# A change to a kernel

A Trainium2 kernel in raw Bass. Each change is traced through the code before it is run; then its result is given, and at the end why.

## The inputs

From the reference program:

~~~python
kernel_name = 'mk_flamingo_gated_d2_seqx_r4_0a4cf0'
~~~

The reference program's inputs, by name, type and shape:

~~~text
x: float32 [2, 1024, 256]
ctx_1024: float32 [2, 77, 256]
mask_BxS2_bf0: bool [2, 77]
g_xattn: float32 [2]
g_ffn: float32 [2]
L0_xattn_Wq: float32 [256, 256]
L0_xattn_bq: float32 [256]
L0_xattn_Wk: float32 [256, 256]
L0_xattn_bk: float32 [256]
L0_xattn_Wv: float32 [256, 256]
L0_xattn_bv: float32 [256]
L0_ffn_w_gate: float32 [768, 256]
L0_ffn_w_up: float32 [768, 256]
L0_ffn_w_down: float32 [256, 768]
L1_xattn_Wq: float32 [256, 256]
L1_xattn_bq: float32 [256]
L1_xattn_Wk: float32 [256, 256]
L1_xattn_bk: float32 [256]
L1_xattn_Wv: float32 [256, 256]
L1_xattn_bv: float32 [256]
L1_xattn_Wo: float32 [256, 256]
L1_xattn_bo: float32 [256]
L1_xattn_logit_scale: float32 [16]
L1_xattn_bias_table: float32 [257, 16]
L1_ffn_w_red: float32 [256, 16]
L1_ffn_wg: float32 [8, 16]
L1_ffn_W1: float32 [8, 256, 512]
L1_ffn_b1: float32 [8, 512]
L1_ffn_W2: float32 [8, 512, 256]
L1_ffn_b2: float32 [8, 256]
~~~

## The kernel

This version passes the check below. Parts that the changes do not touch are left out, as marked.

~~~python
import numpy as np
import concourse.bass as bass
from concourse import mybir
from contextlib import ExitStack
F32 = mybir.dt.float32
BF16 = mybir.dt.bfloat16
I16 = mybir.dt.int16
I32 = mybir.dt.int32
U8 = mybir.dt.uint8
ALU = mybir.AluOpType
ACT = mybir.ActivationFunctionType
AX = mybir.AxisListType
ds = bass.ds
P = 128
NB, S, D = 2, 1024, 256
NT = NB * S // P
TB = S // P
KEYS = 77
CH = D // P
H, HD = 16, 16
HK = H * KEYS
HQ = 4
HQK = HQ * KEYS
NQ = H // HQ
VE = 2 * HD
F = 768
FJ = F // P
BLK = 32
QB = 512
NQB = NB * S // QB
# ... lines 31 to 35 left out
MAXD = 128
NEAR = 2
EXT = NEAR * P + KEYS - 1
# ... lines 39 to 46 left out
NEG = -(2.0 ** 126)
# ... lines 48 to 52 left out
class Signals:
    def __init__(self, sem):
# ... lines 55 to 58 left out
        self.ld_l1 = sem("ld_l1")
        self.ld_ext = sem("ld_ext")
        self.ld_near = sem("ld_near")
# ... lines 62 to 85 left out
        self.ext_sb = sem("ext_sb")
# ... lines 87 to 134 left out
        self.p_done = sem("p_done")
        self.tq_p = sem("tq_p")
        self.no_done = sem("no_done")
# ... lines 138 to 145 left out
        self.near_sb = sem("near_sb")
        self.const_sb = sem("const_sb")
# ... lines 148 to 209 left out
    def link(self, ins):
        self.eng.wait_ge(self.sem, self.mark(ins))
# ... lines 212 to 217 left out
def flamingo_kernel(nc, a, out):
    ctx = ExitStack()
    with ctx:
        def sb(name, shape, dt=F32):
            return ctx.enter_context(nc.sbuf_tensor(name, shape, dt))
# ... lines 223 to 227 left out
        ext_d = nc.dram_tensor("bias_by_distance", [H, EXT], F32).ap()
# ... lines 229 to 231 left out
        BIGU = sb("big_u", [P, FJ * NB * S])
        TMP = sb("tmp", [P, 6144])
        FW = sb("ffn_w", [P, 4608])
        GT = BIGG[:, :].rearrange("p (j n) -> p j n", j=FJ)
        UT_ = BIGU[:, :].rearrange("p (j n) -> p j n", j=FJ)
        def part(reg, off, shape, dt=F32):
            n = int(np.prod(shape[1:]))
            words = n if dt in (F32, I32) else n // 2
            v = reg[0:shape[0], off:off + words]
            if dt != F32:
                v = v.bitcast(dt)
            if len(shape) == 3:
                v = v.rearrange("p (a b) -> p a b", a=shape[1])
            if len(shape) == 4:
                v = v.rearrange("p (a b c) -> p a b c", a=shape[1], b=shape[2])
            return v
        ident = sb("ident", [P, P])
        flipb = sb("flipb", [P, P], BF16)
        ones = sb("ones", [P, P])
        onesb = sb("onesb", [P, P], BF16)
        before = sb("before", [P, P], BF16)
        headof = sb("headof", [P, 8])
        expand = sb("expand", [H, D])
# ... lines 255 to 271 left out
        CTX = part(BIGU, 8192, [KEYS, NB, D])
        WK0 = part(BIGU, 0, [P, CH, D])
        WQ0 = part(BIGU, 512, [P, CH, D])
        WV0 = part(BIGU, 1024, [P, CH, D])
        bq0 = sb("bq0", [P, CH])
        bk0 = sb("bk0", [P, CH])
        bv0 = part(BIGU, 8704, [1, D])
        CTXT = part(BIGU, 8960, [P, CH, NB * KEYS])
        WQ0T = part(BIGU, 1536, [P, CH, D])
        K0T = part(BIGU, 2048, [P, CH, NB * KEYS])
        A0 = sb("a0", [P, CH, NB * KEYS])
        V0 = sb("v0", [KEYS, NB, D])
        s0 = part(BIGU, 3072, [P, 4, KEYS])
        R0 = part(BIGU, 3392, [P, NB * KEYS])
        wqm = part(BIGU, 3552, [P, CH])
        y2a = part(BIGU, 4096, [P, 4, D])
        xTa = part(BIGU, 5120, [P, CH, 4 * P])
        pa = part(BIGU, 6144, [P, 4, KEYS])
        pTa = part(BIGU, 6528, [KEYS, 4, P])
        stat = sb("stat", [P, 4, 6])
        stat0 = part(BIGU, 3568, [P, 4, 6])
# ... lines 293 to 298 left out
        WN = part(TMP, 0, [P, 18 * 8, BLK])
# ... lines 300 to 302 left out
        WNI = part(BIGU, 0, [P, 48, BLK])
# ... lines 304 to 314 left out
        ng = part(TMP, 0, [P, 2, HF], I16)
        sig = TMP[:, :].rearrange("p (a b) -> p a b", a=2)[:, :, HF:2 * HF]
        nz = part(TMP, 0, [P, 2, HF], I16)
        nu = part(TMP, HF, [P, 2, HF], I16)
        y3 = part(TMP, 0, [P, 4, D])
# ... lines 320 to 323 left out
        WO1 = sb("wo1", [P, CH, D])
        bq1 = sb("bq1", [P, CH])
        bk1 = sb("bk1", [P, CH])
        bv1 = part(FW, 1536, [1, D])
        CTXLT = part(FW, 1824, [P, CH, NB * KEYS])
        bo1 = sb("bo1", [P, D])
        ls = sb("ls", [H, 1])
        els = sb("els", [H, 1])
        hscale = sb("hscale", [H, 1])
        cscale = sb("cscale", [P, CH])
        keep8 = sb("keep8", [P, NB * KEYS], U8)
        keep = part(FW, 2388, [P, NB * KEYS])
# ... lines 336 to 342 stand in the diff
        rkeep = sb("rkeep", [P, NB])
# ... lines 344 to 355 stand in the diff
        attT = part(BIGG, 11776, [P, 2, D])
        pT = part(BIGU, 8192, [KEYS, 2, H * P])
        oT = part(TMP, 0, [P, 2, NQ * P])
        rd = sb("rd", [P, 2, H])
        mx = sb("mx", [P, 2, HQ])
        WR = part(FW, 1792, [P, CH, G])
        WRT = part(FW, 2132, [G, D])
        wg = sb("wg", [E, G])
        wg2 = sb("wg2", [E, G])
        wgn = sb("wgn", [E, G])
        wss = sb("wss", [E, 3])
        WGNT = sb("wgnT", [G, E])
        GM = sb("gm", [P, CH, 32])
        W1 = part(BIGG, 0, [P, E * CH, HID])
        W2 = part(BIGU, 0, [P, E * HJ, D])
        B1 = part(FW, 0, [P, E * HID])
        B2 = part(TMP, 0, [P, E * D])
        y4 = part(TMP, 4736, [P, 4, D])
        lT = part(BIGG, 11264, [P, 2, P])
        y4T = part(BIGG, 9216, [P, 8, D])
        LG = part(BIGU, 8192, [P, NT, E])
        LX = part(BIGU, 8320, [P, NT, E])
        LM = sb("lm", [P, NT])
        OH = part(BIGU, 8448, [P, NT, E])
        OHB = sb("onehotb", [P, NT, E], BF16)
        CUM = part(BIGU, 8704, [P, NT, E])
# ... lines 382 to 391 left out
        IN_SLOT = part(BIGU, 8832, [P, NT, NS])
        PLACE = part(BIGU, 9216, [P, NT, KINDS * NS], BF16)
        AT_ROW = part(BIGU, 10240, [P, NT, P], BF16)
        KW = KBD[:, :, :].rearrange("p n k -> p (n k)")
# ... lines 396 to 407 left out
        rb = [part(BIGG, 8192, [P, NP + 1, ROW]), part(BIGU, 8192, [P, NP, ROW])]
# ... lines 409 to 414 left out
        NPB = TB // 2
        FAR = NPB - NEAR // 2
        def position(t):
            return t // TB * TB + (t - NEAR) % TB
        def tile_at(p):
            return p // TB * TB + (p + NEAR) % TB
# ... lines 421 to 423 left out
        def _(sp):
# ... lines 425 to 437 left out
            for n, g in enumerate(("g_xattn", "g_ffn")):
                sp.dma_start(gates[:, 2 * n:2 * n + 2], row(a[g]).to_broadcast([P, 2])).then_inc(s.ld_l0, 16)
            for b in range(NB):
                sp.dma_start(X[:, b * TB:(b + 1) * TB, 0:D],
                             a["x"][b].rearrange("(t p) d -> p t d", p=P)).then_inc((s.ld_x, s.ld_x1)[b], 16)
            for n, w in enumerate(("L0_ffn_w_gate", "L0_ffn_w_up")):
                sp.dma_start(WN[:, n * 48:(n + 1) * 48, :].rearrange("p (j q) k -> p j (q k)", j=FJ),
                             a[w].rearrange("(j p) c -> p j c", p=P)).then_inc(s.ld_ffn, 16)
            sp.dma_start(WN[:, 96:144, :].rearrange("p (j q) k -> p j (q k)", j=CH),
                         a["L0_ffn_w_down"].rearrange("(j p) c -> p j c", p=P)).then_inc(s.ld_ffn, 16)
            sp.dma_start(WQ1[:, :, :], chunks(a["L1_xattn_Wq"])).then_inc(s.ld_l1, 16)
            sp.dma_start(WO1[:, :, :], chunks(a["L1_xattn_Wo"])).then_inc(s.ld_l1, 16)
            sp.dma_start(bq1[:, :], column(a["L1_xattn_bq"]), allow_slow_non_contiguous=True).then_inc(s.ld_l1, 16)
            sp.dma_start(bk1[:, :], column(a["L1_xattn_bk"]), allow_slow_non_contiguous=True).then_inc(s.ld_l1, 16)
            sp.dma_start(bo1[:, :], row(a["L1_xattn_bo"]).to_broadcast([P, D])).then_inc(s.ld_l1, 16)
# ... lines 453 to 459 stand in the diff
            sp.dma_start(tabT, a["L1_xattn_bias_table"].rearrange("r h -> h r"), allow_slow_non_contiguous=True).then_inc(s.ld_ext, 16)
            sp.wait_ge(s.ext_sb, 1)
            sp.dma_start(ext_d, ext).then_inc(s.ext_stored, 16)
            sp.wait_ge(s.gu_ps, 2 * FJ * NQB)
            sp.dma_start(CTXL, a["ctx_1024"].rearrange("b k d -> k b d")).then_inc(s.ld_late, 16)
            sp.dma_start(WK1, chunks(a["L1_xattn_Wk"])).then_inc(s.ld_late, 16)
            sp.dma_start(WV1, chunks(a["L1_xattn_Wv"])).then_inc(s.ld_late, 16)
            sp.dma_start(bv1, row(a["L1_xattn_bv"])).then_inc(s.ld_late, 16)
            sp.dma_start(WR, chunks(a["L1_ffn_w_red"])).then_inc(s.ld_late, 16)
# ... lines 469 to 478 stand in the diff
                         a["L1_ffn_W1"].rearrange("e (c p) h -> p e c h", p=P)).then_inc(s.ld_w1, 16)
            sp.dma_start(W2.rearrange("p (e c) h -> p e c h", e=E),
                         a["L1_ffn_W2"].rearrange("e (c p) h -> p e c h", p=P)).then_inc(s.ld_w2, 16)
            sp.wait_ge(s.kbd_sb, 1)
            sp.dma_start(B1, row(a["L1_ffn_b1"].rearrange("e h -> (e h)")).to_broadcast([P, E * HID])).then_inc(s.ld_b1, 16)
            sp.wait_ge(s.x3_done, NT)
            sp.dma_start(B2, row(a["L1_ffn_b2"].rearrange("e h -> (e h)")).to_broadcast([P, E * D])).then_inc(s.ld_b2, 16)
            rows_t = rows_d.rearrange("(t p) c -> p t c", p=P)
            sp.wait_ge(s.ln_row, 1)
            sp.dma_start(rows_t[:, 0:TB, :], X[:, 0:TB, :]).then_inc(s.row_stored0, 16)
            sp.dma_start(rows_t[:, TB + NEAR:NT, :], X[:, TB + NEAR:NT, :]).then_inc(s.row_stored1, 16)
            sp.wait_ge(s.ln_row, 2)
            sp.dma_start(rows_t[:, TB:TB + NEAR, :], X[:, TB:TB + NEAR, :]).then_inc(s.row_stored2, 16)
        @block.gpsimd
        def _(pool):
# ... lines 494 to 498 left out
            pool.tensor_copy(onesb[:, :], ones[:, :])
            c.link(pool.memset(flipb[:, :], 0.0))
            c.link(pool.affine_select(out=flipb[:, :], in_=flipb[:, :], compare_op=ALU.not_equal, fill=1.0,
# ... lines 502 to 515 left out
            c.link(pool.affine_select(out=before[:, :], in_=onesb[:, :], compare_op=ALU.is_gt, fill=0.0,
# ... lines 517 to 531 left out
            def rstds(t, mv_ready, done, per):
                pool.wait_ge(mv_ready, t + 4)
                pool.sem_inc(s.pool_past, 1)
                c.link(pool.tensor_scalar(ve[:, :], mv[:, :, 1], EPS, None, ALU.add))
                pool.tensor_tensor(rstd[:, :], ve[:, :], mhalf[:, 0:4], ALU.pow).then_inc(done, 1)
            def rstds_of(a, b, ready, done, n):
                pool.wait_ge(ready, n)
                c.link(pool.tensor_scalar(ve4[:, a:b], mv4[:, a:b, 1], EPS, None, ALU.add))
                pool.tensor_tensor(rstd4[:, a:b], ve4[:, a:b], mhalf[:, a:b], ALU.pow).then_inc(done, 1)
            def quantised(n, part_):
                b = slice(48 * n, 48 * (n + 1))
                if part_ == 0:
# ... lines 544 to 546 left out
                    pool.tensor_tensor(WNI, WN[:, b, :], wrec[:, b].unsqueeze(2).to_broadcast([P, 48, BLK]),
                                       ALU.mult).then_inc(s.wsteps_sb, 1)
                else:
                    pool.wait_ge(s.wround_sb, n + 1)
                    (pool.tensor_tensor(WN[:, b, :], WNI, wscale[:, b].unsqueeze(2).to_broadcast([P, 48, BLK]),
                                              ALU.mult)).then_inc(s.wq_sb, 1)
            def rstds_a(g):
                rstds_of(4 * g, 4 * g + 4, s.mv_a, s.rstd_a, 4 * g + 4)
            rstds_a(0)
            rstds_a(1)
            for g in range(NT // 4):
                rstds(4 * g, s.mv_b, s.rstd_b, 2)
                if g < 2:
                    rstds_a(g + 2)
                if g == 0:
# ... lines 562 to 583 stand in the diff
            quantised(2, 0)
            quantised(2, 1)
            all_max(MG)
            pool.wait_ge(s.gu_ps, 2 * FJ * NQB)
            pool.tensor_copy(gap, keep8[:, :])
            pool.tensor_scalar(keepv[:, :], keepc8[:, :], -1.0, 1.0, ALU.mult, ALU.add)
            pool.tensor_scalar(keep, keep8[:, :], -1.0, 1.0, ALU.mult, ALU.add).then_inc(s.keep_sb, 1)
            all_max(MZ)
            all_max(MU)
            all_max(MP)
            pool.wait_ge(s.k1_sb, 1)
            K1B = K1T[:, :, :].rearrange("p c (b k) -> p c b k", b=NB)
            for b in range(NB):
                for ci in range(CH):
                    n = (b * CH + ci) * 8
                    last = pool.tensor_tensor(KBD[:, n:n + 8, :],
                                              K1B[:, ci, b, :].unsqueeze(1).to_broadcast([P, 8, KEYS]),
                                              headof[:, :].unsqueeze(2).to_broadcast([P, 8, KEYS]), ALU.mult)
            last.then_inc(s.kbd_sb, 1)
            with pool.Fori(0, NT // 4) as i:
                c.enter(i, 1)
                rstds(4 * i, s.mv_c, s.rstd_c, 1)
            c.leave(NT // 4)
            pool.wait_ge(s.wo_sb, 1)
# ... lines 608 to 621 stand in the diff
            pool.wait_ge(s.coef_sb, 1)
            c.link(pool.tensor_copy(vals[:, :, 2], coef[:, :]))
            c.link(pool.tensor_tensor(rest[:, :], coef[:, :], vals[:, :, 2], ALU.subtract))
            c.link(pool.tensor_copy(vals[:, :, 3], rest[:, :]))
            c.link(pool.tensor_tensor(rest[:, :], rest[:, :], vals[:, :, 3], ALU.subtract))
            pool.tensor_copy(vals[:, :, 4], rest[:, :]).then_inc(s.vals_sb, 1)
            chunk = [n for n, k in enumerate(GATHERS) for _ in range(k)]
            def gather(t):
                pool.indirect_dma_start(rb[t % 2][:, t // 2, :], None, rows_d,
                                        bass.IndirectOffsetOnAxis(gid[:, t:t + 1], 0)).then_inc(s.gathered[chunk[t]], 16)
            def rows_out(t):
                pool.wait_ge(s.res_sb, 2 + t + 1)
                pool.indirect_dma_start(out.rearrange("b s d -> (b s) d"),
                                        bass.IndirectOffsetOnAxis(sid[:, t:t + 1], 0),
# ... lines 636 to 650 left out
        def _(act):
# ... lines 652 to 683 left out
                c.link(act.activation(WNI, WNI, ACT.Copy, bias=MAGIC))
                act.activation(WNI, WNI, ACT.Copy, bias=-MAGIC).then_inc(s.wround_sb, 1)
            xT_out(0)
            weights0(0)
            xT_out(1)
            for g in range(NT // 4):
                weights0T(g)
                if g < NT // 4 - 1:
                    weights0(g + 1)
                if g < NT // 4 - 2:
                    xT_out(g + 2)
                if g == 1:
# ... lines 696 to 702 stand in the diff
            y2T_out(NT // 4 - 1)
            act.sem_inc(s.gu_sb, FJ)
            for q in range(NQB):
                copy(YT[:, :, q * QB:(q + 1) * QB], YT[:, :, q * QB:(q + 1) * QB], s.tq_y, q + 1, s.nq, bias=-MAGIC)
            act.wait_ge(s.pool_consts, 1)
            def gate_out(q, j):
                copy(GT[:, j, q * QB:(q + 1) * QB], pb[j], s.gu_ps, FJ * q + j + 1, s.gu_sb)
            for q in range(NQB):
                if q == 1:
                    rounded(1)
                if q == 2:
                    rounded(2)
                if q == 3:
                    act.activation(warm[:, :], warm[:, :], ACT.Sigmoid)
                for j in range(FJ):
# ... lines 718 to 724 stand in the diff
                c.enter(q, 2)
                for h in range(2):
                    act.wait_ge(s.z_done, 2 * q + h + 1)
                    n3 = ng[:, h, :].rearrange("p (j n) -> p j n", j=3)
                    c.link(act.activation(n3, GT[:, 3 * h:3 * h + 3, ds(q * QB, QB)], ACT.Copy,
                                          scale=sc[:, 13:14]))
                    act.activation(sig[:, h, :], ng[:, h, :], ACT.Sigmoid, scale=sc[:, 12:13]).then_inc(s.sig_done, 1)
                    for j in range(3 * h, 3 * h + 3):
                        copy(UT_[:, j, ds(q * QB, QB)], pb[j], s.gu_ps, FJ * (NQB + q) + j + 1, s.gu_sb)
            c.leave(NQB)
            for g in range(3):
                copy(FW[:, (6 + g) * 512:(7 + g) * 512], pb[g], s.wT_ps, 6 + g + 1, s.wT_sb)
# ... lines 737 to 750 left out
            for b in range(NB):
                copy(V1[:, b * H:(b + 1) * H, 0:HD], pb[5][0:KEYS, b * D:(b + 1) * D].rearrange("p (n d) -> p n d", d=HD),
# ... lines 753 to 755 left out
            def queries(t):
                act.wait_ge(s.q_ps, t + 2)
                for ci in range(CH):
                    ins = act.activation(qT[:, ci, :], pb[4][:, ci * 2 * P:(ci + 1) * 2 * P], ACT.Identity,
                                         bias=bq1[:, ci:ci + 1])
                ins.then_inc(s.q_sb, 2)
            def y3_out(q):
                for u in range(4):
                    o = position(4 * q + u) * P
                    ps = pb[u if q == NQB - 1 else 4 + u]
                    copy(YT[:, :, o:o + P], ps[:, 0:D].rearrange("p (c n) -> p c n", c=CH),
# ... lines 767 to 781 left out
            def pair(t, first=False, last=False):
                for k in range(2 * NQ):
                    if k >= 2:
                        weightsT(t, k - 2)
                    elif not first:
                        weightsT(t - 2, k + 6)
                    if k == 7:
                        heads_out(t, 0)
                        if not last:
                            queries(t + 2)
                    if k == 3 and not first:
                        heads_out(t - 2, 1)
                    e4 = e_[:, k // NQ, (k % NQ) * HQK:(k % NQ + 1) * HQK]
                    act.wait_ge(s.e_sub, NQ * t + k + 1)
                    act.activation(e4, e4, ACT.Exp).then_inc(s.e_exp, 1)
                    if k in (1, 5) and not first:
                        attended(t - 2, k // 4)
            for b in range(NB):
                pair(b * TB, first=b == 0)
                with act.Fori(1, FAR) as i:
                    pair(b * TB + 2 * i)
                pair(b * TB + 2 * FAR, last=b == NB - 1)
# ... lines 804 to 854 left out
        def _(dve):
            c = Chain(dve, s.dve_step)
            def stats(tiles, ready, after=None):
                if after is not None:
                    dve.wait_ge(*after)
                    dve.sem_inc(s.dve_past, 1)
                marks = [c.mark(dve.bn_stats(stat[:, u, :], x)) for u, x in enumerate(tiles)]
                dve.wait_ge(s.dve_step, marks[3])
                dve.sem_inc(s.dve_past, 1)
                for u in range(4):
                    dve.bn_aggr(mv[:, u, :], stat[:, u, :]).then_inc(ready, 1)
            def normalise(u, y, x):
                return dve.tensor_scalar(y, x, mv[:, u, 0:1], rstd[:, u:u + 1], ALU.subtract, ALU.mult)
# ... lines 868 to 879 left out
            def scores0(g):
                b = 4 * g // TB
# ... lines 882 to 885 left out
                for u in range(4):
                    c.mark(dve.scalar_tensor_tensor(s0[:, u, :], pb[2][:, u * KEYS:(u + 1) * KEYS],
                                                    rstd4[:, 4 * g + u:4 * g + u + 1], R0[:, b * KEYS:(b + 1) * KEYS],
                                                    ALU.mult, ALU.add))
# ... lines 890 to 905 left out
            c.link(dve.tensor_reduce(wqm, pb[1].rearrange("p (c n) -> p c n", c=CH), AX.X, ALU.add))
# ... lines 907 to 909 left out
            for ci in range(CH):
                ins = dve.tensor_scalar(K0T[:, ci, :], pb[2][:, ci * NB * KEYS:(ci + 1) * NB * KEYS],
                                        bk0[:, ci:ci + 1], D ** -0.5, ALU.add, ALU.mult)
# ... lines 913 to 917 left out
            for g in range(NT // 4):
# ... lines 919 to 922 left out
                for u in range(4):
                    x = X[:, 4 * g + u, 0:D]
                    dve.wait_ge(s.o0_ps, 4 * g + (2 if u < 2 else 4))
                    dve.scalar_tensor_tensor(x, pb[4 + u // 2][:, u % 2 * D:(u % 2 + 1) * D], rden[:, u:u + 1], x,
                                             ALU.mult, ALU.add).then_inc(s.x1_done, 1)
# ... lines 928 to 934 left out
            def scalar(k, in_, op0, s1, op1=None, s2=None):
                c.link(dve.tensor_scalar(sc[:, k:k + 1], in_, s1, s2, op0, op1 if op1 is not None else ALU.bypass))
            def step_of(k, amax, unit):
                if unit is None:
# ... lines 939 to 952 left out
            for q in range(NQB):
                dve.tensor_scalar(YT[:, :, q * QB:(q + 1) * QB], YT[:, :, q * QB:(q + 1) * QB], sc[:, 11:12], MAGIC,
                                  ALU.mult, ALU.add).then_inc(s.tq_y, 1)
# ... lines 956 to 960 left out
            dve.tensor_reduce(wss[:, 0:1], wg2[:, :], AX.X, ALU.add).then_inc(s.wss_sb, 1)
# ... lines 962 to 975 left out
            dve.sem_inc(s.z_done, 2)
            dve.sem_inc(s.scal_g, 1)
            def half(h):
                return slice(3 * h, 3 * h + 3)
            def rounded(q, h):
                dve.wait_ge(s.sig_done, 2 * q + h + 1)
                return c.mark(dve.tensor_scalar(sig[:, h, :], sig[:, h, :], (U16 - 1) / U16, MAGIC / U16,
                                                ALU.min, ALU.add))
            def gated(q, h, mark):
                dve.wait_ge(s.dve_step, mark)
                dve.scalar_tensor_tensor(GT[:, half(h), ds(q * QB, QB)], sig[:, h, :].rearrange("p (j n) -> p j n", j=3),
                                         MAGIC / U16, ng[:, h, :].rearrange("p (j n) -> p j n", j=3),
                                         ALU.subtract, ALU.mult).then_inc(s.z_done, 1)
# ... lines 989 to 1016 left out
            c.link(dve.tensor_reduce(nkeep[:, :], keep.rearrange("p (b k) -> p b k", b=NB), AX.X, ALU.add))
# ... lines 1018 to 1021 left out
            dve.tensor_copy(V1[:, :, HD].rearrange("k (b h) -> k b h", b=NB),
                            keepv[:, :].unsqueeze(2).to_broadcast([KEYS, NB, H])).then_inc(s.keepv_sb, 1)
            dve.wait_ge(s.ar_sb, MZ)
            dve.sem_inc(s.p_done, 2)
            step_of(14, sc[:, 5:6], sc[:, 12:13])
            dve.sem_inc(s.scal_z, 1)
            dve.wait_ge(s.ar_sb, MU)
            step_of(16, sc[:, 7:8], sc[:, 10:11])
            dve.sem_inc(s.scal_u, 1)
# ... lines 1031 to 1046 left out
            with dve.Fori(0, 2 * NQB) as q:
                b = GT[:, :, ds(q * HB, HB)]
                dve.tensor_scalar(b, b, sc[:, 20:21], MAGIC, ALU.mult, ALU.add).then_inc(s.tq_p, 1)
            dve.wait_ge(s.l1_ps, K1)
            c.link(dve.tensor_copy(cscale[:, :], pb[4][:, 0:CH]))
            for ci in range(CH):
                c.link(dve.tensor_scalar(K1T[:, ci, :], pb[4][:, 2 + ci * NB * KEYS:2 + (ci + 1) * NB * KEYS],
                                         bk1[:, ci:ci + 1], cscale[:, ci:ci + 1], ALU.add, ALU.mult))
            c.link(dve.tensor_tensor(K1T[:, :, :], K1T[:, :, :], keep.unsqueeze(1).to_broadcast([P, CH, NB * KEYS]),
                                     ALU.mult))
            c.link(dve.tensor_reduce(kmean[:, :, :], K1T[:, :, :].rearrange("p c (b k) -> p c b k", b=NB), AX.X, ALU.add))
            c.link(dve.tensor_tensor(kmean[:, :, :], kmean[:, :, :], rkeep[:, :].unsqueeze(1).to_broadcast([P, CH, NB]),
                                     ALU.mult))
            for ci in range(CH):
                c.link(dve.tensor_tensor(fill[:, ci, :].rearrange("p (b k) -> p b k", b=NB),
                                         gap.rearrange("p (b k) -> p b k", b=NB),
                                         kmean[:, ci, :].unsqueeze(2).to_broadcast([P, NB, KEYS]), ALU.mult))
            dve.tensor_tensor(K1T[:, :, :], K1T[:, :, :], fill, ALU.add).then_inc(s.k1_sb, 1)
            scalar(21, sc[:, 19:20], ALU.mult, tg[:, 2:3])
            with dve.Fori(0, NT // 4) as i:
                c.enter(i, 4)
                t = 4 * i
                for u in range(4):
                    dve.wait_ge(s.dn_ps, t + u + 1)
                    dve.scalar_tensor_tensor(rows(t + u), pb[u][:, 0:D], sc[:, 21:22], rows(t + u),
                                             ALU.mult, ALU.add).then_inc(s.x2_done, 1)
# ... lines 1073 to 1078 left out
            def head_out(t, u):
                dve.wait_ge(s.o_ps, t + u + 1)
                o = pb[u][:, 0:H * VE].rearrange("p (h d) -> p h d", d=VE)
                c.link(dve.reciprocal(rd[:, u, :], o[:, :, HD]))
                dve.tensor_tensor(att[:, u, :].rearrange("p (h d) -> p h d", d=HD), o[:, :, 0:HD],
                                  rd[:, u, :].unsqueeze(2).to_broadcast([P, H, HD]), ALU.mult).then_inc(s.att_sb, 1)
            def residual(t, tile, u):
                dve.wait_ge(s.wo_ps, t + u + 1)
                dve.tensor_tensor(rows(tile + u), pb[5][:, 0:D], rows(tile + u), ALU.add).then_inc(s.x3_done, 1)
            def moments(t, tile):
                dve.wait_ge(s.x3_done, t + 2)
                dve.sem_inc(s.dve_past, 1)
                for u in range(2):
                    mk = c.mark(dve.bn_stats(stat[:, u, :], rows(tile + u)))
                dve.wait_ge(s.dve_step, mk)
                dve.sem_inc(s.dve_past, 1)
                for u in range(2):
# ... lines 1096 to 1102 stand in the diff
                        if k in (0, 4):
                            head_out(t - 2, k // 4)
                        if k == 3:
                            dve.wait_ge(s.bo_added, 1)
                        if k in (3, 7):
                            residual(t - 2, before, k // 4)
# ... lines 1109 to 1116 stand in the diff
            per = 2 * NQ + 6
            for b in range(NB):
                pair(b * TB, (b - 1) * TB if b else None)
                with dve.Fori(1, FAR) as i:
# ... lines 1121 to 1127 stand in the diff
            def router_in(a, b):
                for p in range(a, b):
                    t = tile_at(p)
                    dve.wait_ge(s.rstd_d, 1 if p < TB else 2 if p < NT - NEAR else 3)
                    if p >= 4:
                        dve.wait_ge(s.y4T_ps, p - 3)
                    dve.tensor_scalar(y4[:, p % 4, :], X[:, t, 0:D], mv4[:, t, 0:1], rstd4[:, t:t + 1],
                                      ALU.subtract, ALU.mult).then_inc(s.y_d, 1)
            def ln_rows(a, b):
# ... lines 1137 to 1143 stand in the diff
            dve.wait_ge(s.rstd_d, 2)
            ln_rows(0, TB)
            ln_rows(TB + NEAR, NT).then_inc(s.ln_row, 1)
            router_in(4, NT - NEAR)
            dve.wait_ge(s.rstd_d, 3)
            ln_rows(TB, TB + NEAR).then_inc(s.ln_row, 1)
            router_in(NT - NEAR, NT)
            dve.wait_ge(s.lg_ps, NT // 4)
            lg = pb[6][:, 0:NT * 32].rearrange("p (b t e) -> p b t e", b=NB, t=TB)
            LGB = LG.rearrange("p (b t) e -> p b t e", b=NB)
            dve.tensor_copy(LGB[:, :, NEAR:TB, :], lg[:, :, 0:TB - NEAR, 0:E])
            c.link(dve.tensor_copy(LGB[:, :, 0:NEAR, :], lg[:, :, TB - NEAR:TB, 0:E]))
            c.link(dve.tensor_reduce(LM[:, :], LG, AX.X, ALU.max))
            LMB = LM[:, :].unsqueeze(2).to_broadcast([P, NT, E])
            dve.tensor_tensor(LX, LG, LMB, ALU.subtract).then_inc(s.lx_sb, 1)
            c.link(dve.tensor_tensor(OH, LG, LMB, ALU.is_ge))
            c.link(dve.tensor_tensor(OH, OH, rank[:, :].unsqueeze(1).to_broadcast([P, NT, E]), ALU.mult))
# ... lines 1161 to 1164 left out
            c.link(dve.tensor_reduce(LM[:, :], LX, AX.X, ALU.add))
# ... lines 1166 to 1168 left out
            c.link(dve.tensor_reduce(tot[:, :], pb[1][:, 0:NT * E].rearrange("p (t e) -> p e t", e=E), AX.X, ALU.add))
            c.link(dve.tensor_scalar(cnt_i[:, :], tot[:, :], float(P - 1), None, ALU.add))
            c.link(dve.tensor_scalar(cnt_i[:, :], cnt_i[:, :], 7, None, ALU.arith_shift_right))
            c.link(dve.tensor_copy(tiles_e[:, :], cnt_i[:, :]))
            c.link(dve.tensor_tensor(earlier[:, :, :], earlier[:, :, :], tiles_e[:, :].unsqueeze(1).to_broadcast([P, E, E]),
                                     ALU.mult))
            c.link(dve.tensor_reduce(start_e[:, :], earlier[:, :, :], AX.X, ALU.add))
            c.link(dve.tensor_scalar(start128[:, :], start_e[:, :], float(P), None, ALU.mult))
            c.link(dve.tensor_tensor(CUM, pb[0][:, 0:NT * E].rearrange("p (t e) -> p t e", e=E),
                                     start128[:, :].unsqueeze(1).to_broadcast([P, NT, E]), ALU.add))
            c.link(dve.tensor_tensor(CUM, CUM, OH, ALU.mult))
            c.link(dve.tensor_reduce(LM[:, :], CUM, AX.X, ALU.add))
# ... lines 1181 to 1185 left out
            c.link(dve.tensor_tensor(IN_SLOT, nth[:, :].unsqueeze(1).to_broadcast([P, NT, NS]),
                                     quo[:, :].unsqueeze(2).to_broadcast([P, NT, NS]), ALU.is_equal))
            dve.wait_ge(s.vals_sb, 1)
            dve.tensor_tensor(PLACE.rearrange("p t (k n) -> p t k n", k=KINDS),
                              IN_SLOT.unsqueeze(2).to_broadcast([P, NT, KINDS, NS]),
                              vals[:, :, :].unsqueeze(3).to_broadcast([P, NT, KINDS, NS]),
                              ALU.mult).then_inc(s.place_sb, 1)
            for g in range(NT // 4):
                dve.tensor_tensor(AT_ROW[:, 4 * g:4 * g + 4, :], lane[:, :].unsqueeze(1).to_broadcast([P, 4, P]),
                                  rem[:, 4 * g:4 * g + 4].unsqueeze(2).to_broadcast([P, 4, P]),
                                  ALU.is_equal).then_inc(s.at_row_sb, 1)
            c.link(dve.tensor_tensor(slot[:, :, :], slot[:, :, :],
                                     start_e[:, 1:E].unsqueeze(1).to_broadcast([P, NS, E - 1]), ALU.is_ge))
            c.link(dve.tensor_reduce(eslot[:, :], slot[:, :, :], AX.X, ALU.add))
# ... lines 1200 to 1203 left out
            c.link(dve.scalar_tensor_tensor(tok, owner[:, 0, :], float(P), owner[:, 1, :], ALU.mult, ALU.add))
            dve.tensor_scalar(gid, tok, -float(P), 0.0, ALU.add, ALU.max)
            c.link(dve.tensor_scalar(gone, tok, 0.0, float(NOWHERE), ALU.is_equal, ALU.mult))
            dve.scalar_tensor_tensor(sid, tok, -float(P), gone, ALU.add, ALU.add).then_inc(s.owner_sb, 1)
            c.link(dve.tensor_tensor(coef_s, owner[:, 2, :], owner[:, 3, :], ALU.add))
            c.link(dve.tensor_tensor(coef_s, coef_s, owner[:, 4, :], ALU.add))
            dve.wait_ge(s.ld_b1, 16)
            dve.wait_ge(s.ld_b2, 16)
            def bias1(u, i):
                e = dve.value_load(EXPS[0:1, ds(2 * i + u, 1)], min_val=0, max_val=E - 1)
                dve.wait_ge(s.h_ps, 2 * i + u + 1)
                dve.tensor_tensor(hb[:, u, :], pb[2 + u], B1[:, ds(e * HID, HID)], ALU.add).then_inc(s.hb_sb, 1)
# ... lines 1216 to 1218 left out
            def result(u, i, first=False):
# ... lines 1220 to 1224 left out
                c.link(dve.tensor_tensor(ob[:, u, :], pb[6 + u][:, 0:D], B2[:, ds(e * D, D)], ALU.add))
                dve.scalar_tensor_tensor(res[:, u, :], ob[:, u, :], coef_s[:, ds(2 * i + u, 1)], row[:, 0:D],
                                         ALU.mult, ALU.add).then_inc(s.res_sb, 1)
# ... lines 1228 to 1234 left out
            dve.sem_inc(s.res_sb, 2)
# ... lines 1236 to 1248 left out
        def _(pe):
            def mm(out_, lhsT, rhs, first, last):
                return pe.matmul(out_, lhsT=lhsT, rhs=rhs, start=first, stop=last)
# ... lines 1252 to 1263 left out
            def keysT(ps, w, ctx, done):
                for dj in range(CH):
                    for ci in range(CH):
                        ins = mm(ps[:, dj * NB * KEYS:(dj + 1) * NB * KEYS], w[:, ci, dj * P:(dj + 1) * P],
                                 ctx[:, ci, :], ci == 0, ci == CH - 1)
                ins.then_inc(done, 1)
            def values(ps, w, bias, ctx, done):
                for b in range(NB):
                    for ci in range(CH):
                        mm(ps[0:KEYS, b * D:(b + 1) * D], ctx[:, ci, b * KEYS:(b + 1) * KEYS], w[:, ci, :], ci == 0, False)
                    ins = mm(ps[0:KEYS, b * D:(b + 1) * D], ones[0:1, 0:KEYS], bias, False, True)
# ... lines 1275 to 1280 left out
            for ci in range(CH):
                for dj in range(CH):
                    mm(pb[3][:, ci * NB * KEYS:(ci + 1) * NB * KEYS], WQ0T[:, dj, ci * P:(ci + 1) * P], K0T[:, dj, :],
                       dj == 0, dj == CH - 1)
            for dj in range(CH):
                ins = mm(pb[3][:, 320:320 + NB * KEYS], bq0[:, dj:dj + 1].to_broadcast([P, P]), K0T[:, dj, :],
                         dj == 0, dj == CH - 1)
            ins.then_inc(s.a0_ps, 1)
            def transposed(ps, y, done):
                for ci in range(CH):
                    ins = pe.transpose(ps[:, ci * P:(ci + 1) * P], y[:, ci * P:(ci + 1) * P], ident[:, :])
# ... lines 1292 to 1301 left out
            def scores0(g):
                sl = slice(4 * g // TB * KEYS, (4 * g // TB + 1) * KEYS)
# ... lines 1304 to 1306 left out
                for u in range(4):
                    for ci in range(CH):
                        ins = mm(pb[2][:, u * KEYS:(u + 1) * KEYS], xTa[:, ci, u * P:(u + 1) * P], A0[:, ci, sl],
# ... lines 1310 to 1316 left out
            def attended0(g):
# ... lines 1318 to 1320 left out
                for u in range(4):
                    mm(pb[4 + u // 2][:, u % 2 * D:(u % 2 + 1) * D], pTa[:, u, :], V0[:, 4 * g // TB, :],
# ... lines 1323 to 1345 left out
            WF = TMP[:, 0:4608]
# ... lines 1347 to 1349 left out
            def weightsT(w, ps):
                for k in range(4):
                    ins = pe.transpose(ps[:, k * P:(k + 1) * P], WF[:, src[4 * w + k]:src[4 * w + k] + P], ident[:, :])
# ... lines 1353 to 1359 left out
            mm(pb[3][:, 0:P], ones[:, :], diag[:, :], True, True).then_inc(s.ar_sb, 1)
            pe.wait_ge(s.wT_sb, 3)
            pe.wait_ge(s.y2T_sb, CH * NQB)
            for n, w in enumerate((WGT, WUT)):
# ... lines 1364 to 1369 left out
                with pe.Fori(0, NQB) as q:
                    if n == 0:
                        pe.wait_ge(s.nq, q + 1)
                    for j in range(FJ):
                        pe.wait_ge(s.gu_sb, FJ * (n * NQB + q) + j + 1)
                        for ci in range(CH):
                            ins = mm(pb[j], w[:, ci, j * P:(j + 1) * P], YT[:, ci, ds(q * QB, QB)], ci == 0, ci == CH - 1)
                        ins.then_inc(s.gu_ps, 1)
            def layer1_operands():
# ... lines 1379 to 1389 left out
                for ci in range(CH):
                    ins = mm(pb[4][:, ci:ci + 1], expand[:, ci * P:(ci + 1) * P], hscale[:, :], True, True)
# ... lines 1392 to 1402 left out
                for ci in range(CH):
                    ins = mm(pb[7][:, ci * E:(ci + 1) * E], WRT[:, ci * P:(ci + 1) * P], WGNT[:, :], True, True)
# ... lines 1405 to 1407 left out
            def down(q):
                for u in range(4):
# ... lines 1410 to 1413 left out
                    for j in range(FJ):
                        ins = mm(pb[u][:, 0:D], UT_[:, j, t * P:(t + 1) * P], WDT[:, j, :], j == 0, j == FJ - 1)
                    ins.then_inc(s.dn_ps, 1)
            def queries(t):
                for dj in range(CH):
                    for ci in range(CH):
                        ins = mm(pb[4][:, dj * 2 * P:(dj + 1) * 2 * P], WQ1[:, ci, dj * P:(dj + 1) * P],
# ... lines 1421 to 1432 left out
            pe.wait_ge(s.gu_sb, FJ + 2 * FJ * NQB)
            pe.sem_inc(s.y3T_ps, 4)
            for q in range(NQB):
                down(q)
                if q:
                    y3_in(q - 1)
            pe.wait_ge(s.y3T_sb, 4 * NQB - 7)
            queries(0)
            y3_in(NQB - 1)
            def scores(b, k, near):
                u, hq = k // NQ, k % NQ
# ... lines 1444 to 1454 stand in the diff
                pe.wait_ge(s.e_exp, NQ * t + k + 1)
                for h in range(HQ):
                    ins = pe.transpose(pb[6 + k % 2][0:KEYS, h * P:(h + 1) * P],
                                       e_[:, u, hq * HQK + h * KEYS:hq * HQK + (h + 1) * KEYS], ident[:, :])
                ins.then_inc(s.pT_ps, 1)
            def heads(b, t, k):
                u, hq = k // NQ, k % NQ
                pe.wait_ge(s.pT_sb, NQ * t + k + 1)
                for g in range(HQ):
                    h = hq * HQ + g
                    ins = mm(pb[u][g * VE:(g + 1) * VE, hq * P:(hq + 1) * P], V1[:, b * H + h, :],
                             pT[:, u, h * P:(h + 1) * P], True, True)
                if hq == NQ - 1:
                    ins.then_inc(s.oT_ps, 1)
            def tokens_back(t, u):
                pe.wait_ge(s.oT_sb, t + u + 1)
                for hq in range(NQ):
                    ins = pe.transpose(pb[u][:, hq * P:(hq + 1) * P], oT[:, u, hq * P:(hq + 1) * P], ident[:, :])
# ... lines 1473 to 1476 left out
            def project(t, u):
                pe.wait_ge(s.attT_sb, t + u + 1)
                for ci in range(CH):
                    ins = mm(pb[5][:, 0:D], attT[:, u, ci * P:(ci + 1) * P], WO1[:, ci, :], ci == 0, ci == CH - 1)
# ... lines 1481 to 1490 left out
            def pair(b, t, near, before, last=False):
                pe.wait_ge(s.q_sb, t + 2)
                for k in range(2 * NQ):
                    if k >= 2:
                        weightsT(t, k - 2)
                    elif before is not None:
                        weightsT(t - 2, k + 6)
                    scores(b, k, near)
                    if k == 7 and not last:
                        queries(t + 2)
                    if k >= 3:
                        heads(b, t, k - 3)
                    if before is not None:
                        end_of_pair(before, t - 2, k)
                    if k == 7:
# ... lines 1506 to 1518 stand in the diff
                    weightsT(NT - 2, k + 6)
                end_of_pair(NB - 1, NT - 2, k)
            def y4_in(g):
                for p in range(4 * g, 4 * g + 4):
                    if p >= 4:
                        pe.wait_ge(s.y4T_sb, p - 3)
                    pe.wait_ge(s.y_d, p + 1)
                    transposed(pb[p % 4], y4[:, p % 4, :], s.y4T_ps)
            def logits(g):
                if g == 1:
                    pe.wait_ge(s.x3_done, NT)
                if g >= 2:
                    pe.wait_ge(s.lT_sb, g - 1)
                for ci in range(CH):
                    for u in range(4):
                        pe.wait_ge(s.y4T_sb, 4 * g + u + 1)
                        ins = mm(pb[4 + g % 2][32 * u:32 * (u + 1), 0:P], GM[:, ci, :],
# ... lines 1536 to 1550 left out
            mm(pb[1][:, 0:NT * E], onesb[:, :], oh, True, True)
            mm(pb[0][:, 0:NT * E], before[:, :], oh, True, False)
            for t in range(NT - 1):
                n = NT - 1 - t
                ins = mm(pb[0][:, (t + 1) * E:NT * E].rearrange("p (t e) -> p t e", e=E), onesb[:, :],
                         OHB[:, t:t + 1, :].to_broadcast([P, n, E]), False, t == NT - 2)
            ins.then_inc(s.cnt_ps, 1)
            pe.wait_ge(s.place_sb, 1)
            for t in range(NT):
                pe.wait_ge(s.at_row_sb, t // 4 + 1)
                ins = mm(pb[7][:, 0:KINDS * NS], AT_ROW[:, t, :], PLACE[:, t, :], t == 0, t == NT - 1)
# ... lines 1562 to 1570 left out
            def layer1(u, i):
                e = pe.value_load(EXPS[0:1, ds(2 * i + u, 1)], min_val=0, max_val=E - 1)
                pe.wait_ge(s.ysT_sb, 2 * i + u + 1)
                for ci in range(CH):
                    ins = mm(pb[2 + u], ysT[:, u, ci * P:(ci + 1) * P], W1f[:, ds(e * (CH * HID) + ci * HID, HID)],
# ... lines 1576 to 1582 left out
            def layer2(u, i):
# ... lines 1584 to 1586 left out
                for j in range(HJ):
                    ins = mm(pb[6 + u][:, 0:D], hT[:, u, j * P:(j + 1) * P], W2f[:, ds(e * (HJ * D) + j * D, D)],
# ... lines 1589 to 1626 left out
~~~

## The check

Each version is built for the chip and then run in the instruction-level simulator with its race detector on. The run must end, and the outputs must be finite and agree with the reference within bounds. A version can fail by a data race, a semaphore race, a deadlock, NaN or inf, wrong values, a read of memory that it has not written, or a refusal by the build. The simulator fills memory that was never written with NaN and refuses most reads of bytes that still belong to an earlier tile.

## Change 1, to the kernel above

~~~diff
--- before.py
+++ after.py
@@ -336,7 +336,6 @@
         K1T = part(FW, 0, [P, CH, NB * KEYS])
         KBD = sb("k_blockdiag", [P, NB * CH * 8, KEYS])
         V1 = sb("v1", [KEYS, NB * H, VE])
-        mrow8 = sb("mrow8", [1, NB * KEYS], U8)
         keepc8 = sb("keepc8", [KEYS, NB], U8)
         keepv = sb("keepv", [KEYS, NB])
         nkeep = sb("nkeep", [P, NB])
@@ -344,12 +343,11 @@
         kmean = sb("kmean", [P, CH, NB])
         gap = part(FW, 2542, [P, NB * KEYS])
         fill = part(FW, 2696, [P, CH, NB * KEYS])
-        mrow = part(BIGU, 10720, [1, NB * KEYS])
-        MROW = sb("mask_row", [1, NB, HK], BF16)
+        mneg = sb("mask_neg", [P, NB * KEYS])
         tabT = part(BIGU, 7168, [H, 2 * MAXD + 1])
         ext = part(BIGU, 7680, [H, EXT])
-        BN = part(TMP, 1024, [P, NEAR * 3, HK], BF16)
-        bstage = part(TMP, 4736, [P, HK])
+        BN = part(TMP, 1024, [P, NB, NEAR * HK])
+        BR = part(BIGU, 3072, [P, NEAR * HK])
         e_ = part(BIGG, 8192, [P, 2, HK])
         qT = part(BIGG, 10752, [P, CH, 2 * P])
         att = part(BIGG, 11264, [P, 2, D])
@@ -453,7 +451,6 @@
             sp.dma_start(ls[:, :], a["L1_xattn_logit_scale"].rearrange("(h a) -> h a", a=1)).then_inc(s.ld_l1, 16)
             mask = a["mask_BxS2_bf0"].rearrange("b k -> (b k)").rearrange("(a n) -> a n", a=1)
             sp.dma_start(keep8[:, :], mask.to_broadcast([P, NB * KEYS])).then_inc(s.ld_l1, 16)
-            sp.dma_start(mrow8[:, :], mask).then_inc(s.ld_l1, 16)
             sp.dma_start(wg[:, :], a["L1_ffn_wg"]).then_inc(s.ld_l1, 16)
             sp.dma_start(keepc8[:, :], a["mask_BxS2_bf0"].rearrange("b k -> k b"),
                          allow_slow_non_contiguous=True).then_inc(s.ld_l1, 16)
@@ -469,10 +466,8 @@
             sp.wait_ge(s.ext_stored, 16)
             sp.wait_ge(s.p_done, 2 + 2 * NQB)
             for n in range(NEAR):
-                if n:
-                    sp.wait_ge(s.near_sb, n)
-                sp.dma_start(bstage.rearrange("p (h k) -> p h k", h=H),
-                             bass.AP(tensor=ext_d.tensor, offset=EXT - KEYS - n * P - (P - 1),
+                sp.dma_start(BR[:, n * HK:(n + 1) * HK].rearrange("p (h k) -> p h k", h=H),
+                             bass.AP(tensor=ext_d.tensor, offset=n * P,
                                      ap=[[1, P], [EXT, H], [1, KEYS]])).then_inc(s.ld_near, 16)
             sp.wait_ge(s.dn_ps, NT)
             sp.dma_start(W1.rearrange("p (e c) h -> p e c h", e=E),
@@ -562,22 +557,17 @@
                     quantised(0, 0)
                 if g == 1:
                     quantised(0, 1)
-            pool.wait_ge(s.ld_l1, 16 * 10)
+            pool.wait_ge(s.ld_l1, 16 * 9)
             def all_max(n):
                 pool.wait_ge(s.am_sb, n)
                 k = 2 * (n - 1)
                 pool.partition_all_reduce(sc[:, k + 1:k + 2], sc[:, k:k + 1], P,
                                           bass.bass_isa.ReduceOp.max).then_inc(s.ar_sb, 1)
             quantised(1, 0)
-            c.link(pool.tensor_scalar(mrow, mrow8[:, :], NEG, None, ALU.mult))
-            mrow3 = mrow.rearrange("p (b k) -> p b k", b=NB)
-            for b in range(NB):
-                ins = pool.tensor_copy(MROW[:, b, :].rearrange("p (h k) -> p h k", h=H),
-                                       mrow3[:, b, :].unsqueeze(1).to_broadcast([1, H, KEYS]))
-            ins.then_inc(s.const_sb, 1)
+            pool.tensor_scalar(mneg[:, :], keep8[:, :], NEG, None, ALU.mult).then_inc(s.const_sb, 1)
             pool.wait_ge(s.ld_ext, 16)
-            c.link(pool.tensor_copy(ext[:, 0:MAXD - 1], tabT[:, 0:1].to_broadcast([H, MAXD - 1])))
-            pool.tensor_copy(ext[:, MAXD - 1:EXT], tabT[:, 0:EXT - MAXD + 1]).then_inc(s.ext_sb, 1)
+            c.link(pool.tensor_copy(ext[:, EXT - MAXD + 1:EXT], tabT[:, 0:1].to_broadcast([H, MAXD - 1])))
+            pool.tensor_copy(ext[:, 0:EXT - MAXD + 1], tabT[:, 0:EXT - MAXD + 1][:, ::-1]).then_inc(s.ext_sb, 1)
             pool.wait_ge(s.wss_sb, 1)
             pool.tensor_tensor(wss[:, 1:2], wss[:, 0:1], half[:, :], ALU.pow).then_inc(s.wnorm_sb, 1)
             quantised(1, 1)
@@ -608,14 +598,14 @@
             pool.wait_ge(s.y_c, NT)
             pool.tensor_tensor(X[:, :, 0:D], X[:, :, 0:D], bo1[:, :].unsqueeze(1).to_broadcast([P, NT, D]),
                                ALU.add).then_inc(s.bo_added, 1)
-            for n in range(NEAR):
-                pool.wait_ge(s.ld_near, 16 * (n + 1))
-                for k in range(3):
-                    ins = pool.tensor_copy(BN[:, 3 * n + k, :], bstage)
-                    if k < 2:
-                        c.link(ins)
-                        c.link(pool.tensor_tensor(bstage, bstage, BN[:, 3 * n + k, :], ALU.subtract))
-                ins.then_inc(s.near_sb, 1)
+            pool.wait_ge(s.const_sb, 1)
+            pool.wait_ge(s.ld_near, 16 * NEAR)
+            for b in range(NB):
+                c.link(pool.tensor_tensor(BN[:, b, :].rearrange("p (h k) -> p h k", h=NEAR * H),
+                                          BR.rearrange("p (h k) -> p h k", h=NEAR * H)[:, :, ::-1],
+                                          mneg[:, b * KEYS:(b + 1) * KEYS].unsqueeze(1).to_broadcast([P, NEAR * H, KEYS]),
+                                          ALU.add))
+            pool.sem_inc(s.near_sb, 1)
             rstds_of(0, TB, s.mv_d, s.rstd_d, TB)
             rstds_of(TB + NEAR, NT, s.mv_d, s.rstd_d, NT - NEAR)
             rstds_of(TB, TB + NEAR, s.mv_d, s.rstd_d, NT)
@@ -696,7 +686,7 @@
                     rounded(0)
                 if g:
                     y2T_out(g - 1)
-            act.wait_ge(s.ld_l1, 16 * 10)
+            act.wait_ge(s.ld_l1, 16 * 9)
             act.activation(els[:, :], ls[:, :], ACT.Exp).then_inc(s.els_sb, 1)
             for g in range(3):
                 copy(FW[:, (3 + g) * 512:(4 + g) * 512], pb[g], s.wT_ps, g + 1, s.wT_sb)
@@ -718,7 +708,6 @@
                     gate_out(q, j)
             for g in range(3):
                 copy(FW[:, g * 512:(g + 1) * 512], pb[(6, 7, 0)[g]], s.wT_ps, 3 + g + 1, s.wT_sb)
-            act.wait_ge(s.const_sb, 1)
             act.wait_ge(s.ext_stored, 16)
             act.wait_ge(s.scal_g, 1)
             with act.Fori(0, NQB) as q:
@@ -1096,7 +1085,7 @@
                     mk = c.mark(dve.bn_aggr(mv[:, u, :], stat[:, u, :]))
                 dve.wait_ge(s.dve_step, mk)
                 dve.tensor_copy(mv4[:, ds(tile, 2), :], mv[:, 0:2, :]).then_inc(s.mv_d, 2)
-            def pair(t, before):
+            def pair(t, before, near=None):
                 for k in range(2 * NQ):
                     u, hq = k // NQ, k % NQ
                     if before is not None:
@@ -1109,8 +1098,13 @@
                     s4 = pb[2 + k % 2][:, 0:HQK].rearrange("p (h k) -> p h k", h=HQ)
                     m4 = mx[:, k % 2, :]
                     dve.wait_ge(s.s_ps, NQ * t + k + 1)
+                    e4 = e_[:, u, hq * HQK:(hq + 1) * HQK].rearrange("p (h k) -> p h k", h=HQ)
+                    if near is not None:
+                        o = u * HK + hq * HQK
+                        c.link(dve.tensor_tensor(e4, s4, BN[:, near, o:o + HQK].rearrange("p (h k) -> p h k", h=HQ), ALU.add))
+                        s4 = e4
                     c.link(dve.tensor_reduce(m4, s4, AX.X, ALU.max))
-                    dve.tensor_tensor(e_[:, u, hq * HQK:(hq + 1) * HQK].rearrange("p (h k) -> p h k", h=HQ), s4,
+                    dve.tensor_tensor(e4, s4,
                                       m4.unsqueeze(2).to_broadcast([P, HQ, KEYS]), ALU.subtract).then_inc(s.e_sub, 1)
                 if before is not None:
                     moments(t - 2, before)
@@ -1121,7 +1115,8 @@
                     c.enter(i - 1, per)
                     pair(b * TB + 2 * i, b * TB + NEAR + 2 * i - 2)
                 c.leave(FAR - 1)
-                pair(b * TB + 2 * FAR, b * TB + TB - 2)
+                dve.wait_ge(s.near_sb, 1)
+                pair(b * TB + 2 * FAR, b * TB + TB - 2, b)
             head_out(NT - 2, 0)
             residual(NT - 2, (NB - 1) * TB, 0)
             head_out(NT - 2, 1)
@@ -1137,7 +1132,6 @@
                 dve.tensor_copy(X[:, a:b, RSTD], rstd4[:, a:b])
                 return dve.scalar_tensor_tensor(X[:, a:b, NMR], mv4[:, a:b, 0], -1.0, rstd4[:, a:b],
                                                 ALU.mult, ALU.mult)
-            dve.wait_ge(s.near_sb, NEAR)
             router_in(0, 4)
             residual(NT - 2, (NB - 1) * TB, 1)
             moments(NT - 2, (NB - 1) * TB)
@@ -1444,11 +1438,7 @@
                 ps = pb[2 + k % 2][:, 0:HQK]
                 cols = slice(hq * HQK, (hq + 1) * HQK)
                 ci, n = hq // 2, (b * CH + hq // 2) * 8 + (hq % 2) * HQ
-                ins = mm(ps, qT[:, ci, u * P:(u + 1) * P], KBD[:, n:n + HQ, :].rearrange("p h k -> p (h k)"), True, not near)
-                if near:
-                    for m in range(3):
-                        mm(ps, flipb[:, :], BN[:, 3 * u + m, cols], False, False)
-                    ins = mm(ps, onesb[0:1, :], MROW[0:1, b, cols], False, True)
+                ins = mm(ps, qT[:, ci, u * P:(u + 1) * P], KBD[:, n:n + HQ, :].rearrange("p h k -> p (h k)"), True, True)
                 ins.then_inc(s.s_ps, 1)
             def weightsT(t, k):
                 u, hq = k // NQ, k % NQ
@@ -1506,13 +1496,11 @@
                         tokens_back(t, 0)
             pe.wait_ge(s.kbd_sb, 1)
             pe.wait_ge(s.wo_sb, 1)
-            pe.wait_ge(s.const_sb, 1)
             pe.wait_ge(s.y3T_sb, NT)
             for b in range(NB):
                 pair(b, b * TB, False, b - 1 if b else None)
                 with pe.Fori(1, FAR) as i:
                     pair(b, b * TB + 2 * i, False, b)
-                pe.wait_ge(s.near_sb, NEAR)
                 pair(b, b * TB + 2 * FAR, True, b, b == NB - 1)
             for k in range(7):
                 if k < 2:
~~~

### Trace

**Step 1. The hunks in order.**
- Buffers: `mrow8`, `mrow`, `MROW` and `bstage` go. `mneg` [128,154] F32 comes. `BN` becomes F32 [P, 2, 2464] at TMP 1024. `BR` [P, 2464] comes at BIGU 3072.
- SP loads: the `mrow8` load goes from `ld_l1`. The near loads now fill both halves of `BR` with no `near_sb` wait between them, and the DRAM offset becomes `n * P`.
- Pool constants: the `ld_l1` target becomes 16*9. `mneg` is built with `const_sb`. `ext` is built reversed.
- Pool near bias: one F32 add per batch from `BR` and `mneg` to `BN`, then `sem_inc(near_sb, 1)`.
- ACT: `ld_l1` target 16*9, and the `const_sb` wait goes.
- DVE: `pair` gets `near`, adds `BN` to the PSUM scores into `e_`, and waits for `near_sb` 1 before the last pair of each batch. The later `near_sb` wait goes.
- PE: the bias and mask matmuls go, as do the `const_sb` and `near_sb` waits.

**Step 2. Does the `ld_l1` count hold?** The remaining increments are WQ1, WO1, bq1, bk1, bo1, ls, keep8, wg and keepc8: nine, so 144. Both waits ask for 16*9. It agrees.

**Step 3. Is the reversed table the same bias?** EXT = 256 + 76 = 332. The old `ext` held tab[0] for 0..126 and tab[i] at 127+i. The new `ext` puts the reversed 205 values at 0..204 and tab[0] at 205..331, so new[x] = old[331-x]. Before, after the flip, row p and key k read old[332-77-128n-p+k] = old[255-128n-p+k]. Now `BR` column k' holds new[128n+p+k'], read at k' = 76-k, which gives new[128n+p+76-k] = old[255-128n-p+k]. They are equal. The highest index is 128+127+76 = 331, inside a row.

**Step 4. Does `BN` fit, and what lies on it?** It takes 2*2464 = 4928 words, TMP 1024..5951, within 6144. `oT` and `y3` occupy 0..1023 and stay clear. `y4` at 4736..5759 now overlaps it. `router_in(0, 4)` is the printed writer of `y4`; it comes on DVE after the last `pair`, whose `BN` adds each went through `c.link`. `B2` is loaded after `x3_done` reaches NT, which DVE raises after those adds. The TMP overlap closes through those links.

**Step 5. The new DVE add.** `dve.tensor_tensor(e4, s4, BN[...], ALU.add)` has one PSUM and one SBUF input, which the Trainium skill's "PSUM — Partial Sum Buffer" allows (at most one tensor input from PSUM). The add is linked before the max. `near` is 0 or 1 and `o` = u*1232 + hq*308, topping out at 2156 + 308 = 2464. In range.

**Step 6. Semaphores of the near path.** Pool waits for `ld_near` 32, which comes from two DMAs, so only both complete can meet it. `near_sb` goes to 1 after two linked adds. DVE waits for 1 in both batches. Pool needs `y_c` NT before that, as it did, and the far pairs do not hold it up. PE's last-pair scores no longer touch `BN`. No cycle appears in the printed lines.

**Step 7. Who owns BIGU 3072..5535 when the `BR` DMAs fire?** The DMAs wait for:
`sp.wait_ge(s.ext_stored, 16)` and `sp.wait_ge(s.p_done, 2 + 2 * NQB)`, that is 10. Only the next line after them is `sp.wait_ge(s.dn_ps, NT)`.
`UT_` is all of BIGU, 6 blocks of 2048 words. `BR` covers j=1 from column 1024 on, and j=2 columns 0..1439. PE's `down(q)` reads `UT_[:, j, t * P:(t + 1) * P]` for every j, and `dn_ps` rises with those matmuls. For j=1 and t=8 the words are 2048+1024 = 3072..3199, the first words of `BR`. For j=2, t=0 they are 4096..4223, also inside.
Does `p_done` 10 follow `down`? The increments of 2*NQB are in omitted lines. The old `bstage` used this wait to guard TMP. In the printed code, the later `tq_p` loop still scales `GT`, and `down` consumes the result from `UT_`. The ACT step that fills `UT_` from `GT` is left out. Nothing printed puts the `down` reads before the DMA: SP has waited for no `dn_ps`. The DMA can overwrite the down-projection's operands.

**Step 8. Could a later order save it?** W2 gives a second test that does not depend on the hidden phase. `LG` [P,16,E] at 8192 ends where `LX` begins at 8320, so E = 8. `pb[2 + u]` is added whole to a HID-wide slice of `B1`, so HID = 512 and HJ = 4. `W2` is then 8*4*256 = 8192 words at BIGU 0, covering all of `BR`. SP issues it after `dn_ps` NT alone. Pool reads `BR` in the two new adds after `y_c` NT and `ld_near` 32. SP never waits for `near_sb`; its old `near_sb` wait has been removed. So W2's write and Pool's read of `BR` are unordered.
W2 and the `BR` DMAs are also both writes from SP with no `ld_near` wait on SP. "DMA: Bandwidth & Descriptors" in the Trainium skill says two DMAs on one queue are not ordered, and only the completion semaphore orders them.

**Step 9. What Pool would read.** `y_c` NT comes after the residuals of all tiles, hence after `dn_ps` NT has been reached. SP is released at `dn_ps` NT and starts W1, then W2, while Pool still waits for the last normalisation and adds `bo1` over 16 tiles. So W2 may well land in `BR` first and the near bias would be weights. That would also give wrong values, but the unordered access comes with it.

**Step 10. Remaining places.** `mneg` costs 616 bytes per partition against 4928 for `MROW` and 154 for `mrow8`, so space shrinks. `mneg` is written once after `ld_l1`; Pool waits for `const_sb` before using it. The ACT `const_sb` wait protected `mrow` in BIGU from `UT_` writes, and `mrow` no longer exists. `ext` and `tabT` stay guarded by `ext_stored`.

**Step 11. Weighing.** Arithmetic, counts and operands hold. The placement of `BR` in BIGU does not: its DMA is not ordered with the `UT_` reads of `down`, and its Pool read is not ordered with the W2 load. The first is met earlier, and the second stands from printed lines alone. The race detector is expected to report an unordered overlap before any output is compared; wrong values are the runner-up.

Verdict before the run: it fails with a data race (chance of passing: 4 in 100).

### Result

The version failed with a data race.

~~~text
RaceCondition: Single-core race (core 0)
WRITE(big_u) without proper synchronization with prior op WRITE(big_u) that updates ld_near to 16, but this WRITE only waited on ld_near >= 0. The prior op is SDMA packets on HWDGE queue of SP (qSPDynamicHW) engines 0,1,2,3,4,5,6,7,8,9,10,11,12,13,14,15 (#30 on engine 0).
Prior Instruction I-86 :  SP DMACopy wait:S[p_done]>=10 out=[dt.float32@big_u_set+3072:[[12288, 128], [77, 16], [1, 77]]] in=[dt.float32@bias_by_distance_set:[[1, 128], [332, 16], [1, 77]]] queue=qSPDynamicHW mode=Copy oob_is_err=True cce_op=AluOpType.bypass single_packet=False ant_dge_precooked=True  update:S[ld_near]+=16
Current Instruction I-771 : ACT Activation out=[dt.float32@big_u_set:R[Activation_tmp_769][[12288, 128], [2048, 6], [1, 256]]] in=[dt.float32@big_g_set:R[Activation_tmp_767][[12288, 128], [2048, 6], [1, 256]], -12582912, 1, 0] func=ActivationFunctionType.Copy  update:S[no_done]++1
~~~

## Trying a fix

Step 7 found this: I-86, released by `p_done` 10, fills `BR` at BIGU 3072, while I-771 on ACT fills `UT_` there. Step 8 found the same slip against `W2`. `BR` can leave BIGU; the second half of `BN`, in TMP, serves if keys stay reversed until DVE reads.

~~~diff
--- before.py
+++ after.py
@@ -348,5 +348,5 @@
         ext = part(BIGU, 7680, [H, EXT])
         BN = part(TMP, 1024, [P, NB, NEAR * HK])
-        BR = part(BIGU, 3072, [P, NEAR * HK])
+        BR = part(TMP, 1024 + NEAR * HK, [P, NEAR * HK])
         e_ = part(BIGG, 8192, [P, 2, HK])
         qT = part(BIGG, 10752, [P, CH, 2 * P])
@@ -466,9 +466,9 @@
             sp.wait_ge(s.ext_stored, 16)
             sp.wait_ge(s.p_done, 2 + 2 * NQB)
+            sp.wait_ge(s.dn_ps, NT)
             for n in range(NEAR):
                 sp.dma_start(BR[:, n * HK:(n + 1) * HK].rearrange("p (h k) -> p h k", h=H),
                              bass.AP(tensor=ext_d.tensor, offset=n * P,
                                      ap=[[1, P], [EXT, H], [1, KEYS]])).then_inc(s.ld_near, 16)
-            sp.wait_ge(s.dn_ps, NT)
             sp.dma_start(W1.rearrange("p (e c) h -> p e c h", e=E),
                          a["L1_ffn_W1"].rearrange("e (c p) h -> p e c h", p=P)).then_inc(s.ld_w1, 16)
@@ -603,6 +603,6 @@
             for b in range(NB):
                 c.link(pool.tensor_tensor(BN[:, b, :].rearrange("p (h k) -> p h k", h=NEAR * H),
-                                          BR.rearrange("p (h k) -> p h k", h=NEAR * H)[:, :, ::-1],
-                                          mneg[:, b * KEYS:(b + 1) * KEYS].unsqueeze(1).to_broadcast([P, NEAR * H, KEYS]),
+                                          BR.rearrange("p (h k) -> p h k", h=NEAR * H),
+                                          mneg[:, b * KEYS:(b + 1) * KEYS][:, ::-1].unsqueeze(1).to_broadcast([P, NEAR * H, KEYS]),
                                           ALU.add))
             pool.sem_inc(s.near_sb, 1)
@@ -1102,5 +1102,5 @@
                     if near is not None:
                         o = u * HK + hq * HQK
-                        c.link(dve.tensor_tensor(e4, s4, BN[:, near, o:o + HQK].rearrange("p (h k) -> p h k", h=HQ), ALU.add))
+                        c.link(dve.tensor_tensor(e4, s4, BN[:, near, o:o + HQK].rearrange("p (h k) -> p h k", h=HQ)[:, :, ::-1], ALU.add))
                         s4 = e4
                     c.link(dve.tensor_reduce(m4, s4, AX.X, ALU.max))
~~~

`BR` becomes TMP 3488..5951, exactly `BN[:, 1, :]`, clear of `UT_` and `W2`. Pool fills batch 0 first, then batch 1 in place element by element. Moving the `dn_ps` wait ahead puts PE's use of the down weights in TMP before the loads and adds no dependency for Pool. One reversal of table and mask remains, on DVE. The main risk is a left-out tile or access in TMP; passing is likely. Chance of passing: 84 in 100.

The patched version passed the check.

The run confirms the new place of `BR` and the key order; no chip ran it. The move cures the fault and removes the overlap with `W2`, as far as the left-out accesses to TMP allow. The earlier wait would probably also order the named pair, since `down` reads what ACT writes, but it would leave the overlap with `W2`. The earlier `dn_ps` wait is likely more order than needed, was not tested alone, and gives up overlap of the near loads with `down`. Its reason guesses at left-out transposes. "One reversal of table and mask remains, on DVE" is false: Pool also reads `mneg` with `[:, ::-1]`.

## Why change 1 failed

A DMA into shared bytes must be ordered with every other access to them, and `p_done` does not order this load with ACT's fill of `UT_`. That rule comes from the message. The Trainium skill's "DMA: Bandwidth & Descriptors" supports it: only a DMA's full semaphore increment shows that its data has landed. Before the change the same wait guarded `bstage`, in TMP. On a chip an early load could be overwritten by ACT, and a late one could spoil operands of `down`; neither was run.

The trace in hindsight. The forecast was right, and step 7 decided it. It paired the load with PE's reads in `down`; the message pairs it with ACT's write of the `UT_` values that `down` reads, in lines left out; there the load is the prior operation and ACT's write the current one. So the try's "Step 7 found this" credits step 7 with a pair that it did not name. The cause is the same misplacement. Step 9's "`y_c` NT comes after the residuals of all tiles" rests on left-out increments. The second fault, W2's load over `BR` while Pool may still read it, is not named by the message and was not run alone; the patched version has `BR` in TMP, so it lacks it. Its pass supports step 3's index arithmetic, since the table is still built reversed, and step 2's count of nine loads.

To carry over. When a staging buffer moves to another shared region, check that the DMA's existing wait covers every earlier writer and reader of the new bytes, and that each later writer of them is ordered after the buffer's reads, since a wait that guarded the old region need not guard the new one.
